# A change to a kernel

A Trainium2 kernel in raw Bass. Each change is traced through the code before it is run; then its result is given, and at the end why.

## The inputs

From the reference program:

~~~python
kernel_name = 'mk_audio_tower_d2_tok_audfeat512_r4_7933b7'
~~~

The reference program's inputs, by name, type and shape:

~~~text
x: float32 [8, 64, 256]
L0_tok_weight: float32 [128, 64, 9]
L0_tok_bias: float32 [128]
L0_attn_w_qkv: float32 [384, 128]
L0_attn_w_proj: float32 [128, 128]
L0_attn_b_proj: float32 [128]
L0_attn_paramR: float32 [1]
L0_ffn_Wg: float32 [128, 16]
L0_ffn_bg: float32 [16]
L0_ffn_We: float32 [16, 128, 128]
L0_ffn_be: float32 [16, 128]
L1_attn_Wq: float32 [512, 128]
L1_attn_Wk: float32 [512, 128]
L1_attn_Wv: float32 [512, 128]
L1_attn_Wo: float32 [128, 512]
L1_ffn_gate_w: float32 [128, 8]
L1_ffn_gate_b: float32 [8]
L1_ffn_w1: float32 [8, 128, 256]
L1_ffn_b1: float32 [8, 256]
L1_ffn_w2: float32 [8, 256, 128]
L1_ffn_b2: float32 [8, 128]
~~~

## The kernel

This version passes the check below. Parts that the changes do not touch are left out, as marked.

~~~python
from contextlib import ExitStack
import numpy as np
import concourse.bass as bass
from concourse import mybir
ALU = mybir.AluOpType
ACT = mybir.ActivationFunctionType
AX = mybir.AxisListType
F32 = mybir.dt.float32
BF16 = mybir.dt.bfloat16
U32 = mybir.dt.uint32
STOP = 99
P = 128
B, CIN, L = 8, 64, 256
C, TAPS, PAD = 128, 9, 4
NT = B * L // P
H, DH = 8, 16
NHEAD = B * H
NPIECE = 3
KROWS = NPIECE * DH
QROW = 64
ROWS = QROW + NPIECE
CHUNK = 2 * L
NCHUNK = DH // 2
GUARD = 1e-7
RANGE_SCALE = 2.0 ** 62
EXP_EVEN = 0x7F000000
EXP_FLIP = 0x7F800000
ATTN_EPS = 1e-6
LN_EPS = 1e-5
MAGIC = 1.5 * 2.0 ** 23
PI = float(np.float32(np.pi))
HALF_PI = float(np.nextafter(np.float32(np.pi / 2), np.float32(0)))
E0 = 16
H1, D1 = 8, 64
INNER = H1 * D1
E1, F1 = 8, 256
NG = 4
def build(nc, x, conv_w, conv_b, w_qk, w_v, w_proj, b_proj, param_r, gate0_w, gate0_b, exp0_w, exp0_b,
          wq1, wk1, wv1, wo1, gate1_w, gate1_b, w1, b1, w2, b2, neg_mask, ident_in, out):
    with ExitStack() as ctx:
        def sb(name, shape, dt=F32):
            return ctx.enter_context(nc.sbuf_tensor(name, shape, dt))
        def sem(name):
            return ctx.enter_context(nc.semaphore(name))
        bank = [ctx.enter_context(nc.psum_tensor(f"bank{i}", [P, 512], F32)) for i in range(8)]
        q_dram = nc.dram_tensor("q_pieces", [NPIECE, 2, NHEAD, DH * L], BF16, kind="Internal").ap()
        k_dram = nc.dram_tensor("k_pieces", [NPIECE, NHEAD, DH, 2, L], BF16, kind="Internal").ap()
        ident = sb("ident", [P, P])
# ... lines 49 to 80 left out
        qk = sb("qk", [P, 2, 2, B * L])
        rest = sb("rest", [P, 2, B * L])
        piece = [[sb(f"piece{p}_{s}", [P, 2, B * L], BF16) for s in range(2)] for p in range(2)]
        k_op = [sb(f"k_op{i}", [P, 2, L], BF16) for i in range(2)]
        q_op = [sb(f"q_op{i}", [P, 2, DH * L], BF16) for i in range(2)]
        num = sb("num", [P, CHUNK])
        den = sb("den", [P, CHUNK])
        scale_f = sb("scale_f", [P, CHUNK])
        num_f = sb("num_f", [P, L])
        den_f = sb("den_f", [P, L])
        rec_f = sb("rec_f", [P, L])
        ratio = [sb(f"ratio{i}", [P, L]) for i in range(2)]
        score2 = sb("score2", [P, L])
        weight4 = [sb(f"weight4_{i}", [P, 2, L]) for i in range(2)]
# ... lines 95 to 130 left out
        LNC = [0]
        def ln_math(dve, nth):
            def step(ins):
                LNC[0] += 1
                ins.then_inc(ln_chain, 1)
                dve.wait_ge(ln_chain, LNC[0])
# ... lines 137 to 144 left out
            step(nc.vector.tensor_scalar(v2, v, 1.0 / C, LN_EPS, ALU.mult, ALU.add))
            nc.vector.scalar_tensor_tensor(var, d2, 0.25, v2, ALU.mult, ALU.add).then_inc(ln_var, 1)
            dve.wait_ge(ln_std, nth + 1)
            step(nc.vector.reciprocal(y, sd))
# ... lines 149 to 152 left out
        def ln_sqrt(act, nth):
            act.wait_ge(ln_var, nth + 1)
            nc.scalar.activation(ln[:, 8, :], ln[:, 7, :], ACT.Sqrt).then_inc(ln_std, 1)
        class Turn:
            def __init__(self, name):
                self.norm_ready = sem(name + "_norm_ready")
                self.norm_used = sem(name + "_norm_used")
                self.turned = sem(name + "_turned")
                self.copied = sem(name + "_copied")
                self.t_used = sem(name + "_t_used")
        t2, t5, t6, t7, t8 = (Turn(f"t{n}") for n in (2, 5, 6, 7, 8))
        qkv_done = sem("qkv_done"); qk_taken = sem("qk_taken"); v_taken = sem("v_taken")
        red = sem("red"); hi_done = sem("hi_done"); sub_done = sem("sub_done"); piece_out = [sem(f"piece_out{n}") for n in range(2 * NPIECE)]
        op_in = [sem(f"op_in{i}") for i in range(2)]; op_free = sem("op_free"); op_zero = sem("op_zero"); op_one = sem("op_one"); op_mask = sem("op_mask")
        mm_num = sem("mm_num"); mm_den = sem("mm_den"); sin_done = sem("sin_done")
        num_used = sem("num_used"); den_used = sem("den_used"); fold = sem("fold")
        ratio_ready = sem("ratio_ready"); sq_done = sem("sq_done"); w4_ready = sem("w4_ready")
        av_done = sem("av_done"); av_copied = sem("av_copied")
        o_chain = sem("o_chain"); proj_done = sem("proj_done"); proj_taken = sem("proj_taken"); h_sum = sem("h_sum")
# ... lines 172 to 180 left out
        wp_ready = sem("wp_ready"); wp_turned = sem("wp_turned"); wp_copied = sem("wp_copied")
        b2_done = sem("b2_done"); h_done = sem("h_done"); hid_ready = sem("hid_ready")
        e_done = sem("e_done"); e_sum = sem("e_sum"); out_done = sem("out_done"); wp_zero = sem("wp_zero")
        nW = [0, 0, 0]
        block = ctx.enter_context(nc.Block())
        @block.sync
        def _(sp):
            def load(dst, src, s, k):
                sp.dma_start(dst, src).then_inc(s, 16)
                nW[k] += 16
            cw = conv_w[0:8].rearrange("(j two) c o -> two c j o", two=2)
            load(conv_w_sb[0:CIN, 0:4, :], cw[0], s_w, 0)
            load(conv_w_sb[CIN:P, 0:4, :], cw[1], s_w, 0)
            load(conv_w_sb[0:CIN, 4, :], conv_w[8], s_w, 0)
            load(conv_b_sb[:, :], conv_b.rearrange("(a n) -> a n", a=1).to_broadcast([P, C]), s_w, 0)
            sp.wait_ge(x_clear, 2)
            with sp.Fori(0, B // 2) as it:
                for j in range(2):
                    sp.wait_ge(x_free, it * 2 + j + 1)
                    src = x[bass.ds(it * 2 + j, 1)].rearrange("a c l -> (a c) l")
                    sp.dma_start(xs[j][0:CIN, PAD:PAD + L], src).then_inc(x_in[j], 16)
                    sp.dma_start(xs[j][CIN:P, PAD - 1:PAD - 1 + L], src).then_inc(x_in[j], 16)
            sp.wait_ge(op_zero, 4)
            for j in range(2):
                for s in range(2):
                    sp.dma_start(q_op[j][0:KROWS, s, :], neg_mask).then_inc(op_mask, 16)
            for n in range(2 * NPIECE if STOP >= 3 else 0):
                p, s = n // 2, n % 2
                sp.wait_ge(hi_done, n + 1)
                t = piece[p % 2][s]
                sp.dma_start(q_dram[p, s].rearrange("(b g) (d t) -> (g d) b t", g=H, d=DH),
                             t[:, 0, :].rearrange("p (b t) -> p b t", b=B)).then_inc(piece_out[n], 16)
                sp.dma_start(k_dram[p, :, :, s, :].rearrange("(b g) d t -> (g d) b t", g=H),
                             t[:, 1, :].rearrange("p (b t) -> p b t", b=B)).then_inc(piece_out[n], 16)
            for n in range(2 * NPIECE if STOP >= 3 else 0):
                sp.wait_ge(piece_out[n], 32)
            with sp.Fori(0, NHEAD // 2 if STOP >= 4 else 1) as it:
                for j in range(2 if STOP >= 4 else 0):
                    i = it * 2 + j
                    sp.wait_ge(op_free, i + 1)
                    sp.dma_start(k_op[j][0:KROWS, :, :].rearrange("r s t -> r (s t)"),
                                 k_dram[:, bass.ds(i, 1)].rearrange("p i d s t -> p (i d) (s t)")).then_inc(op_in[j], 16)
                    sp.dma_start(q_op[j][QROW:QROW + NPIECE, :, :],
                                 q_dram[:, :, bass.ds(i, 1), :].rearrange("p s i n -> p s (i n)")).then_inc(op_in[j], 16)
            sp.wait_ge(g_idx, 1) if STOP >= 6 else None
            sp.dma_start(idx_row[0:1, :], idx0[:, 0:1]).then_inc(g_row, 16) if STOP >= 6 else None
            sp.wait_ge(g_row, 16) if STOP >= 6 else None
            with sp.Fori(0, B // 2 if STOP >= 6 else 1) as it:
                for j in range(2 if STOP >= 6 else 0):
                    sp.wait_ge(y_sum, it * 4 + (2 * j + 1))
                    e = sp.value_load(idx_row[0:1, bass.ds(it * 2 + j, 1)], min_val=0, max_val=E0 - 1)
                    sp.dma_start(w_sel[j][:, :], exp0_w[bass.ds(e, 1)].rearrange("a d o -> (a d) o")).then_inc(g_in[j], 16)
                    sp.dma_start(b_sel[j][:, :], exp0_b[bass.ds(e, 1), :].to_broadcast([P, C])).then_inc(g_in[j], 16)
            sp.wait_ge(e_sum, 1)
            sp.dma_start(out.rearrange("b (u p) c -> p (b u) c", p=P), h[:, :, :]).then_inc(out_done, 16)
            sp.wait_ge(out_done, 16)
        @block.gpsimd
        def _(pool):
            for j in range(2):
                nc.gpsimd.memset(xs[j][:, :], 0.0).then_inc(x_clear, 1)
            nc.gpsimd.memset(v_ext[:, :, :, :], 1.0).then_inc(v_set, 1)
            nc.gpsimd.memset(ones[:, :], 1.0).then_inc(s_ones, 1)
            for j in range(2):
                nc.gpsimd.memset(k_op[j][:, :, :], 0.0).then_inc(op_zero, 1)
                nc.gpsimd.memset(q_op[j][:, :, :], 0.0).then_inc(op_zero, 1)
            pool.wait_ge(op_zero, 4)
            for j in range(2):
                nc.gpsimd.memset(k_op[j][QROW:QROW + NPIECE, :, :], 1.0).then_inc(op_one, 1)
            pool.wait_ge(op_one, 2)
            nc.gpsimd.memset(w_pad[:, :, :], 0.0).then_inc(wp_zero, 1)
            nc.gpsimd.iota(iota[:, :, :], pattern=[[0, NT], [1, E1]], base=0, channel_multiplier=0,
                           allow_small_or_imprecise_dtypes=True).then_inc(r_iota, 1)
        @block.scalar
        def _(act):
            def load(dst, src, s, k):
                act.dma_start(dst, src).then_inc(s, 16)
                nW[k] += 16
            load(ident[:, :], ident_in, s_w2, 1)
# ... lines 259 to 283 left out
            with act.Fori(0, B // 2) as it:
# ... lines 285 to 288 left out
                for j in range(2):
                    act.wait_ge(qkv_done, it * 4 + 2 * j + 1)
                    nc.scalar.activation(qk[:, 1, :, bass.ds((it * 2 + j) * L, L)],
                                         bank[2 + j][:, :].rearrange("p (s t) -> p s t", s=2),
                                         ACT.Copy, scale=r_col[:, 0:1]).then_inc(qk_taken, 1)
            for n in range(2 * NPIECE):
                p, s = n // 2, n % 2
                src = [[qk[:, 0], qk[:, 1]], [rest, qk[:, 0]], [rest, qk[:, 0]]]
                if p == 0:
                    act.wait_ge(red, 4) if s == 0 else act.wait_ge(qk_taken, B + 1)
                else:
                    act.wait_ge(sub_done, n - 1)
# ... lines 301 to 303 left out
                in_ = (qk[:, s] if p == 0 else (rest[:, :, :] if s == 0 else qk[:, 0]))
                nc.scalar.copy(dst[:, :, :], in_).then_inc(hi_done, 1)
            if STOP <= 3:
                return
            act.wait_ge(s_rpow, 4)
            act.sem_inc(sq_done, 2)
            act.sem_inc(av_copied, 2)
            def squares(u_wait, i_wait, j, kt):
                act.wait_ge(ratio_ready, u_wait + 1)
                act.wait_ge(w4_ready, u_wait)
                nc.scalar.activation(score2[:, :], ratio[kt][:, :], ACT.Square,
                                     scale=r_pow[:, 3:4]).then_inc(sq_done, 1)
                act.wait_ge(sq_done, u_wait + 3)
                act.wait_ge(av_done, i_wait + 1)
                nc.scalar.activation(weight4[j][:, kt, :], score2[:, :], ACT.Square).then_inc(w4_ready, 1)
            def copy_av(i, j):
                act.wait_ge(av_done, i + 3)
                nc.scalar.copy(o_raw[:, bass.ds(i, 1), :, :].rearrange("p i u d -> p (i u d)"),
                               bank[6 + j][:, 0:2 * (DH + 1)]).then_inc(av_copied, 1)
            def sines(i, kt, c0, c1):
                for c in range(c0, c1):
                    act.wait_ge(mm_num, i * 16 + (kt * NCHUNK + c + 1))
                    a = bank[c % 4]
                    nc.scalar.activation(a[:, :], a[:, :], ACT.Sin).then_inc(sin_done, 1)
            def act_head(i, j, first):
                sines(i, 0, 0, 4)
                if not first:
                    squares(i * 2 - 1, i - 1, 1 - j, 1)
                sines(i, 0, 4, 8)
                sines(i, 1, 0, 4)
                squares(i * 2, i, j, 0)
                if not first:
                    copy_av(i - 1, 1 - j)
                sines(i, 1, 4, 8)
            act_head(0, 0, True)
            with act.Fori(0, NHEAD // 2 - 1) as it:
                act_head(it * 2 + 1, 1, False)
                act_head(it * 2 + 2, 0, False)
            act_head(NHEAD - 1, 1, False)
            squares(2 * NHEAD - 1, NHEAD - 1, 1, 1)
            copy_av(NHEAD - 1, 1)
            if STOP <= 4:
                return
# ... lines 347 to 358 left out
            act.wait_ge(g_chain, 3)
            nc.scalar.activation(ex0[:, :], lg0[:, :], ACT.Exp, bias=sm0[:, 1:2], accum_out=sm0[:, 2:3]).then_inc(g_act, 1)
            with act.Fori(0, B // 2) as it:
                for j in range(2):
# ... lines 363 to 396 left out
            with act.Fori(0, NG) as g:
                for n in range(2 * E1):
                    act.wait_ge(h_done, g * 16 + n + 1)
                    act.wait_ge(e_done, g * 8 + (n // 2 + 1))
                    nc.scalar.activation(hid[n % 4][:, :], bank[n % 2][:, :], ACT.Relu,
                                         bias=b1_sb[:, n:n + 1]).then_inc(hid_ready, 1)
        @block.vector
        def _(dve):
            dve.sem_inc(conv_taken, 4)
            for s in (v_taken, proj_taken, y_taken, o_norm, wo_sum, pt_copied, l_taken, fold):
                dve.sem_inc(s, 1)
            dve.wait_ge(s_w, nW[0])
            with dve.Fori(0, B // 2) as it:
                for k in range(4):
                    n = it * 4 + k
                    dve.wait_ge(conv_done, n + 1)
                    nc.vector.tensor_tensor(h[:, bass.ds(n, 1), :].rearrange("p a c -> p (a c)"), bank[k][:, 0:C],
                                            conv_b_sb[:, :], ALU.add).then_inc(conv_taken, 1)
                    dve.wait_ge(conv_taken, n + 5)
                    nc.vector.bn_stats(stats[:, bass.ds(n, 1), :].rearrange("p a s -> p (a s)"),
# ... lines 417 to 421 left out
            def normalise(n, k, turn):
                dve.wait_ge(turn.norm_used, n + 1)
                nc.vector.tensor_scalar(norm[k][:, :], h[:, bass.ds(n, 1), :].rearrange("p a c -> p (a c)"),
                                        mean[:, bass.ds(n, 1)], rstd[:, bass.ds(n, 1)],
                                        ALU.subtract, ALU.mult).then_inc(turn.norm_ready, 1)
# ... lines 427 to 442 left out
            dve.wait_ge(qk_taken, B + 1)
            nc.vector.tensor_scalar(rest[:, :, :], qk[:, 1], 1.0 / PI, MAGIC, ALU.mult, ALU.add).then_inc(red, 1)
            dve.wait_ge(red, 1)
            nc.vector.tensor_scalar(rest[:, :, :], rest[:, :, :], MAGIC, -PI, ALU.subtract, ALU.mult).then_inc(red, 1)
            dve.wait_ge(red, 2)
            nc.vector.tensor_tensor(qk[:, 0], qk[:, 1], rest[:, :, :], ALU.add).then_inc(red, 1)
            dve.wait_ge(red, 3)
            nc.vector.tensor_scalar(qk[:, 0], qk[:, 0], HALF_PI, -HALF_PI, ALU.min, ALU.max).then_inc(red, 1)
            dve.wait_ge(red, 4)
            dve.wait_ge(hi_done, 1)
            nc.vector.tensor_tensor(rest[:, :, :], qk[:, 0], piece[0][0][:, :, :], ALU.subtract).then_inc(sub_done, 1)
            dve.wait_ge(hi_done, 2)
            dve.wait_ge(sub_done, 1)
            nc.vector.tensor_tensor(qk[:, 0], qk[:, 1], piece[0][1][:, :, :], ALU.subtract).then_inc(sub_done, 1)
            dve.wait_ge(hi_done, 3)
            nc.vector.tensor_tensor(rest[:, :, :], rest[:, :, :], piece[1][0][:, :, :], ALU.subtract).then_inc(sub_done, 1)
            dve.wait_ge(hi_done, 4)
            dve.wait_ge(sub_done, 2)
            nc.vector.tensor_tensor(qk[:, 0], qk[:, 0], piece[1][1][:, :, :], ALU.subtract).then_inc(sub_done, 1)
            if STOP <= 3:
                dve.sem_inc(e_sum, 1)
                return
            dve.sem_inc(num_used, 4)
            dve.sem_inc(den_used, 2)
            with dve.Fori(0, NHEAD // 2) as it:
                for j in range(2):
                    for kt in range(2):
                        u = it * 4 + (2 * j + kt)
                        n0 = it * 32 + (2 * j + kt) * NCHUNK
                        for c in range(NCHUNK):
                            dve.wait_ge(sin_done, n0 + (c + 1))
                            if c == 0:
                                dve.wait_ge(fold, u * 6 + 1)
                                nc.vector.tensor_scalar(num[:, :], bank[c % 4][:, :], GUARD, RANGE_SCALE,
                                                        ALU.add, ALU.mult).then_inc(num_used, 1)
                            else:
                                dve.wait_ge(num_used, n0 + (c + 4))
                                nc.vector.scalar_tensor_tensor(num[:, :], bank[c % 4][:, :], GUARD, num[:, :],
                                                               ALU.add, ALU.mult).then_inc(num_used, 1)
                            dve.wait_ge(mm_den, n0 + (c + 1))
                            if c == 0:
                                nc.vector.tensor_scalar(den[:, :], bank[4 + c % 2][:, :], GUARD, RANGE_SCALE,
                                                        ALU.add, ALU.mult).then_inc(den_used, 1)
                            else:
                                dve.wait_ge(den_used, n0 + (c + 2))
                                nc.vector.scalar_tensor_tensor(den[:, :], bank[4 + c % 2][:, :], GUARD, den[:, :],
                                                               ALU.add, ALU.mult).then_inc(den_used, 1)
                        dve.wait_ge(den_used, n0 + (NCHUNK + 2))
                        nc.vector.tensor_scalar(scale_f[:, :].bitcast(U32), den[:, :].bitcast(U32), EXP_EVEN, EXP_FLIP,
                                                ALU.bitwise_and, ALU.bitwise_xor).then_inc(fold, 1)
                        dve.wait_ge(fold, u * 6 + 2)
                        nc.vector.tensor_tensor(den[:, :], den[:, :], scale_f[:, :], ALU.mult).then_inc(fold, 1)
                        dve.wait_ge(num_used, n0 + (NCHUNK + 4))
                        nc.vector.tensor_tensor(num[:, :], num[:, :], scale_f[:, :], ALU.mult).then_inc(fold, 1)
                        dve.wait_ge(fold, u * 6 + 3)
                        nc.vector.tensor_tensor(den_f[:, :], den[:, 0:L], den[:, L:2 * L], ALU.mult).then_inc(fold, 1)
                        dve.wait_ge(fold, u * 6 + 4)
                        nc.vector.tensor_tensor(num_f[:, :], num[:, 0:L], num[:, L:2 * L], ALU.mult).then_inc(fold, 1)
                        dve.wait_ge(fold, u * 6 + 5)
                        nc.vector.reciprocal(rec_f[:, :], den_f[:, :]).then_inc(fold, 1)
                        dve.wait_ge(fold, u * 6 + 7)
                        dve.wait_ge(sq_done, u + 1)
                        nc.vector.tensor_tensor(ratio[kt][:, :], num_f[:, :], rec_f[:, :], ALU.mult).then_inc(ratio_ready, 1)
            if STOP <= 4:
                dve.sem_inc(e_sum, 1)
                return
            dve.wait_ge(av_copied, NHEAD + 2)
            nc.vector.tensor_scalar(o_den[:, :, :], o_raw[:, :, :, DH], ATTN_EPS, None, ALU.add).then_inc(o_chain, 1)
            dve.wait_ge(o_chain, 1)
            nc.vector.reciprocal(o_rec[:, :, :], o_den[:, :, :]).then_inc(o_chain, 1)
            dve.wait_ge(o_chain, 2)
            dve.wait_ge(s_late, nW[2])
# ... lines 515 to 592 left out
                def maxima(m):
                    dve.wait_ge(s_done, b * 16 + (m + 1))
                    nc.vector.tensor_reduce(neg_max[:, m:m + 1], bank[4 + m % 2][:, 0:L], AX.X, ALU.max,
                                            negate=True).then_inc(s_max, 1)
                def copy_pt(m):
                    dve.wait_ge(pt_done, b * 16 + (m + 3))
                    dve.wait_ge(pv_done, b * 16 + (m + 1))
                    nc.vector.tensor_copy(prob_t[m % 2][:, :, :],
                                          bank[6 - 3 * (m % 2)][:, 0:L].rearrange("p (a t) -> p a t", a=2)
                                          ).then_inc(pt_copied, 1)
                def norm_o(u):
                    o_ps = bank[7] if u == 0 else bank[0]
                    dve.wait_ge(s_exp, b * 16 + (8 * (u + 1) + 1))
                    nc.vector.reciprocal(row_rec[:, 8 * u:8 * u + 8], row_sum[:, 8 * u:8 * u + 8]).then_inc(rr, 1)
                    dve.wait_ge(rr, b * 2 + (u + 1))
                    dve.wait_ge(pv_done, b * 16 + (8 * (u + 1) + 2))
                    dve.wait_ge(ot_done, b * 2 + (u + 1))
                    nc.vector.tensor_tensor(o1.rearrange("p (g d) -> p g d", g=H1),
                                            o_ps[:, :].rearrange("p (g d) -> p g d", g=H1),
                                            row_rec[:, 8 * u:8 * u + 8].unsqueeze(2).to_broadcast([P, H1, D1]),
                                            ALU.mult).then_inc(o_norm, 1)
                def add_wo(u):
                    hn = h[:, bass.ds(b * 2 + u, 1), :].rearrange("p a c -> p (a c)")
                    dve.wait_ge(wo_done, b * 2 + (u + 1))
                    dve.wait_ge(h_add, b * 2 + (u + 1))
                    nc.vector.tensor_tensor(hn, bank[2][:, 0:C], hn, ALU.add).then_inc(wo_sum, 1)
                    dve.wait_ge(wo_sum, b * 2 + (u + 2))
                    nc.vector.bn_stats(stats[:, bass.ds(b * 2 + u, 1), :].rearrange("p a s -> p (a s)"), hn).then_inc(stats_done, 1)
# ... lines 621 to 645 left out
            def step(ins):
                cnt[0] += 1
                ins.then_inc(r_chain, 1)
                dve.wait_ge(r_chain, cnt[0])
            def wide(a):
                return a.unsqueeze(2).to_broadcast([P, NT, E1])
# ... lines 652 to 696 left out
        def _(pe):
# ... lines 698 to 715 left out
            def turn(tile0, j, ks, t, dst=None):
                for u in range(2):
                    pe.wait_ge(t.norm_ready, tile0 + (u + 1))
                    nc.tensor.transpose(bank[j][:, u * P:(u + 1) * P], norm[ks + u][:, :], ident[:, :]).then_inc(t.turned, 1)
# ... lines 720 to 722 left out
            with pe.Fori(0, B // 2) as it:
# ... lines 724 to 728 left out
                for j in range(2):
                    pe.wait_ge(t2.copied, it * 2 + (j + 2))
                    pe.wait_ge(qk_taken, it * 2 + 1)
                    pe.wait_ge(v_taken, it * 4 + 1)
                    for s in range(2):
                        mm = nc.tensor.matmul(bank[2 + j][:, s * L:(s + 1) * L], w_qk_sb[:, s * C:(s + 1) * C],
                                              norm_t[j][:, :], start=True, stop=True)
                    mm.then_inc(qkv_done, 1)
                    for u in range(2):
                        mm = nc.tensor.matmul(bank[4 + j][:, u * C:(u + 1) * C], norm_t[j][:, u * P:(u + 1) * P],
                                              w_v_sb[:, :], start=True, stop=True)
                    mm.then_inc(qkv_done, 1)
                    pe.wait_ge(qkv_done, it * 4 + 2 * j + 2)
                    pe.sem_inc(t2.t_used, 1)
            if STOP <= 3:
                return
            pe.wait_ge(qk_taken, B + 1)
            pe.wait_ge(v_taken, NT + 1)
            pe.wait_ge(op_one, 2)
            pe.wait_ge(op_mask, 64)
            pe.sem_inc(op_free, 2)
            pe.sem_inc(av_done, 2)
            def chunks(i, j, kt, c0, c1):
                for c in range(c0, c1):
                    n = i * 16 + (kt * NCHUNK + c)
                    pe.wait_ge(num_used, n + 1)
                    nc.tensor.matmul(bank[c % 4][:, :], k_op[j][0:ROWS, 0, kt * P:(kt + 1) * P],
                                     q_op[j][0:ROWS, 0, c * CHUNK:(c + 1) * CHUNK], start=True, stop=True).then_inc(mm_num, 1)
                    pe.wait_ge(den_used, n + 1)
                    nc.tensor.matmul(bank[4 + c % 2][:, :], k_op[j][0:ROWS, 1, kt * P:(kt + 1) * P],
                                     q_op[j][0:ROWS, 1, c * CHUNK:(c + 1) * CHUNK], start=True, stop=True).then_inc(mm_den, 1)
            def attend(i, j):
                pe.wait_ge(w4_ready, i * 2 + 2)
                pe.wait_ge(av_copied, i + 1)
                for u in range(2):
                    for kt in range(2):
                        mm = nc.tensor.matmul(bank[6 + j][:, u * (DH + 1):(u + 1) * (DH + 1)],
                                              weight4[j][:, kt, u * P:(u + 1) * P],
                                              v_ext[:, bass.ds(i, 1), kt, :].rearrange("p a d -> p (a d)"),
                                              start=(kt == 0), stop=(kt == 1))
                mm.then_inc(av_done, 1)
            def pe_head(i, wait_in, j, first):
                pe.wait_ge(op_in[j], wait_in)
                chunks(i, j, 0, 0, 8)
                chunks(i, j, 1, 0, 4)
                if not first:
                    attend(i - 1, 1 - j)
                chunks(i, j, 1, 4, 8)
                pe.wait_ge(mm_den, i * 16 + 16)
                pe.sem_inc(op_free, 1)
            pe_head(0, 32, 0, True)
            with pe.Fori(0, NHEAD // 2 - 1) as it:
                pe_head(it * 2 + 1, it * 32 + 32, 1, False)
                pe_head(it * 2 + 2, it * 32 + 64, 0, False)
            pe_head(NHEAD - 1, 32 * (NHEAD // 2), 1, False)
            attend(NHEAD - 1, 1)
            if STOP <= 4:
                return
# ... lines 787 to 789 left out
            with pe.Fori(0, B // 2) as it:
# ... lines 791 to 795 left out
                for j in range(2):
                    pe.wait_ge(t5.copied, it * 2 + (j + 2))
                    for u in range(2):
                        pe.wait_ge(proj_taken, it * 4 + 1)
                        nc.tensor.matmul(bank[2 + 2 * j + u][:, 0:C], norm_t[j][:, u * P:(u + 1) * P],
                                         w_proj_sb[:, :], start=True, stop=True).then_inc(proj_done, 1)
                    pe.wait_ge(proj_done, it * 4 + 2 * j + 2)
                    pe.sem_inc(t5.t_used, 1)
# ... lines 804 to 857 left out
                def logits(m):
                    u, g = m // 8, m % 8
                    r = D1 * (g % 2)
                    pe.wait_ge(s_exp, b * 16 + m) if m else None
                    nc.tensor.matmul(bank[4 + m % 2][:, 0:L], q1[r:r + D1, g // 2, u * P:(u + 1) * P],
                                     k1[r:r + D1, g // 2, :], start=True, stop=True).then_inc(s_done, 1)
                def turn_prob(m):
                    pe.wait_ge(s_exp, b * 16 + (m + 2))
                    pe.wait_ge(pt_copied, b * 16 + m) if m else None
                    for a in range(2):
                        mm = nc.tensor.transpose(bank[6 - 3 * (m % 2)][:, a * P:(a + 1) * P],
                                                 prob[m % 2][:, a * P:(a + 1) * P], ident[:, :])
                    mm.then_inc(pt_done, 1)
                def values(m):
                    u, g = m // 8, m % 8
                    o_ps = bank[7] if u == 0 else bank[0]
                    pe.wait_ge(pt_copied, b * 16 + (m + 2))
                    if m == 0:
                        pe.wait_ge(o_norm, b * 2 + 1)
                    for a in range(2):
                        mm = nc.tensor.matmul(o_ps[:, g * D1:(g + 1) * D1], prob_t[m % 2][:, a, :],
                                              v1[:, a, g * D1:(g + 1) * D1], start=(a == 0), stop=(a == 1))
                    mm.then_inc(pv_done, 1)
                def project(u):
                    pe.wait_ge(o_norm, b * 2 + (u + 2))
                    for a in range(4):
                        mm = nc.tensor.transpose(bank[1][:, a * P:(a + 1) * P], o1[:, a * P:(a + 1) * P], ident[:, :])
                    mm.then_inc(ot_done, 1)
                    pe.wait_ge(ot_copied, b * 2 + (u + 1))
                    pe.wait_ge(wo_sum, b * 2 + (u + 1))
                    for a in range(4):
                        mm = nc.tensor.matmul(bank[2][:, 0:C], o1_t[:, a, :], wo1_sb[:, a, :], start=(a == 0), stop=(a == 3))
                    mm.then_inc(wo_done, 1)
# ... lines 891 to 933 left out
                def hidden(e):
                    for f in range(2):
                        n = 2 * e + f
                        pe.wait_ge(hid_ready, g * 16 + n) if n else None
                        nc.tensor.matmul(bank[n % 2][:, :], w1_sb[:, e, f * P:(f + 1) * P],
                                         all_t[:, bass.ds(g * 512, 512)], start=True, stop=True).then_inc(h_done, 1)
                def second(e):
                    pe.wait_ge(hid_ready, g * 16 + (2 * e + 3))
                    pe.wait_ge(y_taken, g * 32 + (NT + 4 * (e - 1) + 1))
                    for t in range(4):
                        for f in range(2):
                            mm = nc.tensor.matmul(bank[2 + e % 2][:, t * C:(t + 1) * C],
                                                  hid[(2 * e + f) % 4][:, t * P:(t + 1) * P], w2_sb[:, 2 * e + f, :],
                                                  start=(f == 0), stop=(f == 1))
                    mm.then_inc(e_done, 1)
# ... lines 949 to 953 left out
_ORDER = ["x", "conv_w", "conv_b", "w_qk", "w_v", "w_proj", "b_proj", "param_r", "gate0_w", "gate0_b", "exp0_w",
          "exp0_b", "wq1", "wk1", "wv1", "wo1", "gate1_w", "gate1_b", "w1", "b1", "w2", "b2", "neg_mask", "ident_in"]
def kernel(x, L0_tok_weight, L0_tok_bias, L0_attn_w_qkv, L0_attn_w_proj, L0_attn_b_proj, L0_attn_paramR, L0_ffn_Wg,
# ... lines 957 to 974 left out
    for name in _ORDER:
        a = np.ascontiguousarray(data[name])
        arrays[f"in_{name}"] = a
        args.append(nc.dram_tensor(f"in_{name}", a.shape, mybir.dt.from_np(a.dtype), kind="ExternalInput").ap())
    args.append(nc.dram_tensor("out_0", (B, L, C), F32, kind="ExternalOutput").ap())
# ... lines 980 to 983 left out
~~~

## The check

Each version is built for the chip and then run in the instruction-level simulator with its race detector on. The run must end, and the outputs must be finite and agree with the reference within bounds. A version can fail by a data race, a semaphore race, a deadlock, NaN or inf, wrong values, a read of memory that it has not written, or a refusal by the build. The simulator fills memory that was never written with NaN and refuses most reads of bytes that still belong to an earlier tile.

## Change 1, to the kernel above

~~~diff
--- before.py
+++ after.py
@@ -19,10 +19,12 @@
 KROWS = NPIECE * DH
 QROW = 64
 ROWS = QROW + NPIECE
-CHUNK = 2 * L
-NCHUNK = DH // 2
+LANES = 4
+CHUNK = LANES * L
+NCHUNK = DH // LANES
+NUNIT = 2 * NHEAD
 GUARD = 1e-7
-RANGE_SCALE = 2.0 ** 62
+LANE_SCALE = 2.0 ** 31
 EXP_EVEN = 0x7F000000
 EXP_FLIP = 0x7F800000
 ATTN_EPS = 1e-6
@@ -42,7 +44,8 @@
             return ctx.enter_context(nc.sbuf_tensor(name, shape, dt))
         def sem(name):
             return ctx.enter_context(nc.semaphore(name))
-        bank = [ctx.enter_context(nc.psum_tensor(f"bank{i}", [P, 512], F32)) for i in range(8)]
+        pair = [ctx.enter_context(nc.psum_tensor(f"pair{i}", [P, 1024], F32)) for i in range(4)]
+        bank = [pair[i // 2][:, (i % 2) * 512:(i % 2 + 1) * 512] for i in range(8)]
         q_dram = nc.dram_tensor("q_pieces", [NPIECE, 2, NHEAD, DH * L], BF16, kind="Internal").ap()
         k_dram = nc.dram_tensor("k_pieces", [NPIECE, NHEAD, DH, 2, L], BF16, kind="Internal").ap()
         ident = sb("ident", [P, P])
@@ -83,9 +86,13 @@
         piece = [[sb(f"piece{p}_{s}", [P, 2, B * L], BF16) for s in range(2)] for p in range(2)]
         k_op = [sb(f"k_op{i}", [P, 2, L], BF16) for i in range(2)]
         q_op = [sb(f"q_op{i}", [P, 2, DH * L], BF16) for i in range(2)]
-        num = sb("num", [P, CHUNK])
-        den = sb("den", [P, CHUNK])
-        scale_f = sb("scale_f", [P, CHUNK])
+        num = [rest[:, 0, i * CHUNK:(i + 1) * CHUNK] for i in range(2)]
+        den = [rest[:, 1, i * CHUNK:(i + 1) * CHUNK] for i in range(2)]
+        first_sin = qk[:, 0, 0, 0:CHUNK]
+        guard_col = sb("guard_col", [P, 1])
+        num8 = qk[:, 0, 1, 0:2 * L]
+        den8 = qk[:, 0, 1, 2 * L:4 * L]
+        scale_f = sb("scale_f", [P, 2 * L])
         num_f = sb("num_f", [P, L])
         den_f = sb("den_f", [P, L])
         rec_f = sb("rec_f", [P, L])
@@ -165,7 +172,11 @@
         red = sem("red"); hi_done = sem("hi_done"); sub_done = sem("sub_done"); piece_out = [sem(f"piece_out{n}") for n in range(2 * NPIECE)]
         op_in = [sem(f"op_in{i}") for i in range(2)]; op_free = sem("op_free"); op_zero = sem("op_zero"); op_one = sem("op_one"); op_mask = sem("op_mask")
         mm_num = sem("mm_num"); mm_den = sem("mm_den"); sin_done = sem("sin_done")
-        num_used = sem("num_used"); den_used = sem("den_used"); fold = sem("fold")
+        num_used = sem("num_used"); den_used = sem("den_used")
+        den_first = sem("den_first"); num_first = sem("num_first"); first_turn = sem("first_turn"); guard_set = sem("guard_set")
+        den8_done = sem("den8_done"); num8_done = sem("num8_done"); scale_done = sem("scale_done")
+        den_scaled = sem("den_scaled"); num_scaled = sem("num_scaled"); den_f_done = sem("den_f_done")
+        num_f_done = sem("num_f_done"); rec_done = sem("rec_done")
         ratio_ready = sem("ratio_ready"); sq_done = sem("sq_done"); w4_ready = sem("w4_ready")
         av_done = sem("av_done"); av_copied = sem("av_copied")
         o_chain = sem("o_chain"); proj_done = sem("proj_done"); proj_taken = sem("proj_taken"); h_sum = sem("h_sum")
@@ -181,6 +192,9 @@
         wp_ready = sem("wp_ready"); wp_turned = sem("wp_turned"); wp_copied = sem("wp_copied")
         b2_done = sem("b2_done"); h_done = sem("h_done"); hid_ready = sem("hid_ready")
         e_done = sem("e_done"); e_sum = sem("e_sum"); out_done = sem("out_done"); wp_zero = sem("wp_zero")
+        def wait(eng, s, value):
+            if not isinstance(value, int) or value > 0:
+                eng.wait_ge(s, value)
         nW = [0, 0, 0]
         block = ctx.enter_context(nc.Block())
         @block.sync
@@ -248,8 +262,50 @@
                 nc.gpsimd.memset(k_op[j][QROW:QROW + NPIECE, :, :], 1.0).then_inc(op_one, 1)
             pool.wait_ge(op_one, 2)
             nc.gpsimd.memset(w_pad[:, :, :], 0.0).then_inc(wp_zero, 1)
+            nc.gpsimd.memset(guard_col[:, :], GUARD * LANE_SCALE).then_inc(guard_set, 1)
             nc.gpsimd.iota(iota[:, :, :], pattern=[[0, NT], [1, E1]], base=0, channel_multiplier=0,
                            allow_small_or_imprecise_dtypes=True).then_inc(r_iota, 1)
+            if STOP <= 3:
+                return
+            def first_factor(u, par):
+                pool.wait_ge(sin_done, u * NCHUNK + 1)
+                pool.sem_inc(first_turn, 1)
+                nc.gpsimd.tensor_scalar(num[par], first_sin, GUARD, LANE_SCALE,
+                                        ALU.add, ALU.mult).then_inc(num_first, 1)
+            def half(dst, src, n):
+                return nc.gpsimd.tensor_tensor(dst, src[:, 0:n], src[:, n:2 * n], ALU.mult)
+            def quotient(u, par, next_u):
+                pool.wait_ge(den_used, u * 3 + 3)
+                half(den8[:, :], den[par], 2 * L).then_inc(den8_done, 1)
+                pool.wait_ge(num_used, u * 3 + 3)
+                half(num8[:, :], num[par], 2 * L).then_inc(num8_done, 1)
+                pool.wait_ge(scale_done, u + 1)
+                pool.wait_ge(den8_done, u + 1)
+                nc.gpsimd.tensor_tensor(den8[:, :], den8[:, :], scale_f[:, :], ALU.mult).then_inc(den_scaled, 1)
+                pool.wait_ge(num8_done, u + 1)
+                nc.gpsimd.tensor_tensor(num8[:, :], num8[:, :], scale_f[:, :], ALU.mult).then_inc(num_scaled, 1)
+                pool.wait_ge(den_scaled, u + 1)
+                wait(pool, rec_done, u)
+                half(den_f[:, :], den8, L).then_inc(den_f_done, 1)
+                pool.wait_ge(num_scaled, u + 1)
+                half(num_f[:, :], num8, L).then_inc(num_f_done, 1)
+                if next_u is not None:
+                    first_factor(next_u, 1 - par)
+                pool.wait_ge(num_f_done, u + 1)
+                pool.wait_ge(rec_done, u + 1)
+                wait(pool, sq_done, u - 1)
+                nc.gpsimd.tensor_tensor(ratio[par][:, :], num_f[:, :], rec_f[:, :], ALU.mult).then_inc(ratio_ready, 1)
+            first_factor(0, 0)
+            first_factor(1, 1)
+            for k in range(1, 4):
+                quotient(k - 1, (k - 1) % 2, k + 1)
+            with pool.Fori(1, NUNIT // 4 - 1) as it:
+                for k in range(4):
+                    quotient(it * 4 + (k - 1), (k - 1) % 2, it * 4 + (k + 1))
+            for k in range(4):
+                u = NUNIT - 4 + k
+                quotient(u - 1, (u - 1) % 2, u + 1 if u + 1 < NUNIT else None)
+            quotient(NUNIT - 1, 1, None)
         @block.scalar
         def _(act):
             def load(dst, src, s, k):
@@ -306,41 +362,44 @@
             if STOP <= 3:
                 return
             act.wait_ge(s_rpow, 4)
-            act.sem_inc(sq_done, 2)
+            act.wait_ge(guard_set, 1)
             act.sem_inc(av_copied, 2)
-            def squares(u_wait, i_wait, j, kt):
-                act.wait_ge(ratio_ready, u_wait + 1)
-                act.wait_ge(w4_ready, u_wait)
-                nc.scalar.activation(score2[:, :], ratio[kt][:, :], ACT.Square,
+            def squares(u, i, par, j):
+                act.wait_ge(ratio_ready, u + 1)
+                nc.scalar.activation(score2[:, :], ratio[par][:, :], ACT.Square,
                                      scale=r_pow[:, 3:4]).then_inc(sq_done, 1)
-                act.wait_ge(sq_done, u_wait + 3)
-                act.wait_ge(av_done, i_wait + 1)
-                nc.scalar.activation(weight4[j][:, kt, :], score2[:, :], ACT.Square).then_inc(w4_ready, 1)
+                act.wait_ge(sq_done, u + 1)
+                act.wait_ge(av_done, i)
+                nc.scalar.activation(weight4[j][:, par, :], score2[:, :], ACT.Square).then_inc(w4_ready, 1)
             def copy_av(i, j):
-                act.wait_ge(av_done, i + 3)
+                act.wait_ge(av_done, i + 2)
                 nc.scalar.copy(o_raw[:, bass.ds(i, 1), :, :].rearrange("p i u d -> p (i u d)"),
                                bank[6 + j][:, 0:2 * (DH + 1)]).then_inc(av_copied, 1)
-            def sines(i, kt, c0, c1):
-                for c in range(c0, c1):
-                    act.wait_ge(mm_num, i * 16 + (kt * NCHUNK + c + 1))
-                    a = bank[c % 4]
+            def act_slot(q, k, early):
+                u, i, par = q * 4 + k, q * 2 + k // 2, k % 2
+                act.wait_ge(mm_num, u * NCHUNK + 1)
+                wait(act, num_first, u)
+                nc.scalar.activation(first_sin, pair[0][:, :], ACT.Sin).then_inc(sin_done, 1)
+                act.wait_ge(mm_den, u * NCHUNK + 1)
+                wait(act, den8_done, u - 1)
+                nc.scalar.activation(den[par], pair[2][:, :], ACT.Identity, bias=guard_col[:, 0:1],
+                                     scale=LANE_SCALE).then_inc(den_first, 1)
+                for c in range(1, NCHUNK):
+                    act.wait_ge(mm_num, u * NCHUNK + (c + 1))
+                    a = pair[c % 2]
                     nc.scalar.activation(a[:, :], a[:, :], ACT.Sin).then_inc(sin_done, 1)
-            def act_head(i, j, first):
-                sines(i, 0, 0, 4)
-                if not first:
-                    squares(i * 2 - 1, i - 1, 1 - j, 1)
-                sines(i, 0, 4, 8)
-                sines(i, 1, 0, 4)
-                squares(i * 2, i, j, 0)
-                if not first:
-                    copy_av(i - 1, 1 - j)
-                sines(i, 1, 4, 8)
-            act_head(0, 0, True)
-            with act.Fori(0, NHEAD // 2 - 1) as it:
-                act_head(it * 2 + 1, 1, False)
-                act_head(it * 2 + 2, 0, False)
-            act_head(NHEAD - 1, 1, False)
-            squares(2 * NHEAD - 1, NHEAD - 1, 1, 1)
+                    if c == 1 and not (early and k < 2):
+                        squares(u - 2, i - 1, par, (k // 2 + 1) % 2)
+                    if c == 2 and par == 1 and not early:
+                        copy_av(i - 2, k // 2)
+            for k in range(4):
+                act_slot(0, k, True)
+            with act.Fori(1, NUNIT // 4) as it:
+                for k in range(4):
+                    act_slot(it, k, False)
+            squares(NUNIT - 2, NHEAD - 1, 0, 1)
+            copy_av(NHEAD - 2, 0)
+            squares(NUNIT - 1, NHEAD - 1, 1, 1)
             copy_av(NHEAD - 1, 1)
             if STOP <= 4:
                 return
@@ -403,7 +462,7 @@
         @block.vector
         def _(dve):
             dve.sem_inc(conv_taken, 4)
-            for s in (v_taken, proj_taken, y_taken, o_norm, wo_sum, pt_copied, l_taken, fold):
+            for s in (v_taken, proj_taken, y_taken, o_norm, wo_sum, pt_copied, l_taken):
                 dve.sem_inc(s, 1)
             dve.wait_ge(s_w, nW[0])
             with dve.Fori(0, B // 2) as it:
@@ -462,47 +521,36 @@
             if STOP <= 3:
                 dve.sem_inc(e_sum, 1)
                 return
-            dve.sem_inc(num_used, 4)
-            dve.sem_inc(den_used, 2)
-            with dve.Fori(0, NHEAD // 2) as it:
-                for j in range(2):
-                    for kt in range(2):
-                        u = it * 4 + (2 * j + kt)
-                        n0 = it * 32 + (2 * j + kt) * NCHUNK
-                        for c in range(NCHUNK):
-                            dve.wait_ge(sin_done, n0 + (c + 1))
-                            if c == 0:
-                                dve.wait_ge(fold, u * 6 + 1)
-                                nc.vector.tensor_scalar(num[:, :], bank[c % 4][:, :], GUARD, RANGE_SCALE,
-                                                        ALU.add, ALU.mult).then_inc(num_used, 1)
-                            else:
-                                dve.wait_ge(num_used, n0 + (c + 4))
-                                nc.vector.scalar_tensor_tensor(num[:, :], bank[c % 4][:, :], GUARD, num[:, :],
-                                                               ALU.add, ALU.mult).then_inc(num_used, 1)
-                            dve.wait_ge(mm_den, n0 + (c + 1))
-                            if c == 0:
-                                nc.vector.tensor_scalar(den[:, :], bank[4 + c % 2][:, :], GUARD, RANGE_SCALE,
-                                                        ALU.add, ALU.mult).then_inc(den_used, 1)
-                            else:
-                                dve.wait_ge(den_used, n0 + (c + 2))
-                                nc.vector.scalar_tensor_tensor(den[:, :], bank[4 + c % 2][:, :], GUARD, den[:, :],
-                                                               ALU.add, ALU.mult).then_inc(den_used, 1)
-                        dve.wait_ge(den_used, n0 + (NCHUNK + 2))
-                        nc.vector.tensor_scalar(scale_f[:, :].bitcast(U32), den[:, :].bitcast(U32), EXP_EVEN, EXP_FLIP,
-                                                ALU.bitwise_and, ALU.bitwise_xor).then_inc(fold, 1)
-                        dve.wait_ge(fold, u * 6 + 2)
-                        nc.vector.tensor_tensor(den[:, :], den[:, :], scale_f[:, :], ALU.mult).then_inc(fold, 1)
-                        dve.wait_ge(num_used, n0 + (NCHUNK + 4))
-                        nc.vector.tensor_tensor(num[:, :], num[:, :], scale_f[:, :], ALU.mult).then_inc(fold, 1)
-                        dve.wait_ge(fold, u * 6 + 3)
-                        nc.vector.tensor_tensor(den_f[:, :], den[:, 0:L], den[:, L:2 * L], ALU.mult).then_inc(fold, 1)
-                        dve.wait_ge(fold, u * 6 + 4)
-                        nc.vector.tensor_tensor(num_f[:, :], num[:, 0:L], num[:, L:2 * L], ALU.mult).then_inc(fold, 1)
-                        dve.wait_ge(fold, u * 6 + 5)
-                        nc.vector.reciprocal(rec_f[:, :], den_f[:, :]).then_inc(fold, 1)
-                        dve.wait_ge(fold, u * 6 + 7)
-                        dve.wait_ge(sq_done, u + 1)
-                        nc.vector.tensor_tensor(ratio[kt][:, :], num_f[:, :], rec_f[:, :], ALU.mult).then_inc(ratio_ready, 1)
+            def scale_and_divide(u, part):
+                if part == 0:
+                    dve.wait_ge(den8_done, u + 1)
+                    wait(dve, num_scaled, u)
+                    nc.vector.tensor_scalar(scale_f[:, :].bitcast(U32), den8[:, :].bitcast(U32), EXP_EVEN, EXP_FLIP,
+                                            ALU.bitwise_and, ALU.bitwise_xor).then_inc(scale_done, 1)
+                else:
+                    dve.wait_ge(den_f_done, u + 1)
+                    wait(dve, ratio_ready, u)
+                    nc.vector.reciprocal(rec_f[:, :], den_f[:, :]).then_inc(rec_done, 1)
+            def dve_slot(q, k, early):
+                u, par = q * 4 + k, k % 2
+                for c in range(1, NCHUNK):
+                    dve.wait_ge(sin_done, u * NCHUNK + (c + 1))
+                    dve.wait_ge(num_first, u + 1) if c == 1 else dve.wait_ge(num_used, u * 3 + (c - 1))
+                    nc.vector.scalar_tensor_tensor(num[par], pair[c % 2][:, :], GUARD, num[par],
+                                                   ALU.add, ALU.mult).then_inc(num_used, 1)
+                    dve.wait_ge(mm_den, u * NCHUNK + (c + 1))
+                    dve.wait_ge(den_first, u + 1) if c == 1 else dve.wait_ge(den_used, u * 3 + (c - 1))
+                    nc.vector.scalar_tensor_tensor(den[par], pair[2][:, :], GUARD, den[par],
+                                                   ALU.add, ALU.mult).then_inc(den_used, 1)
+                    if c != 2 and not (early and k == 0):
+                        scale_and_divide(u - 1, 0 if c == 1 else 1)
+            for k in range(4):
+                dve_slot(0, k, True)
+            with dve.Fori(1, NUNIT // 4) as it:
+                for k in range(4):
+                    dve_slot(it, k, False)
+            scale_and_divide(NUNIT - 1, 0)
+            scale_and_divide(NUNIT - 1, 1)
             if STOP <= 4:
                 dve.sem_inc(e_sum, 1)
                 return
@@ -747,16 +795,13 @@
             pe.wait_ge(op_one, 2)
             pe.wait_ge(op_mask, 64)
             pe.sem_inc(op_free, 2)
-            pe.sem_inc(av_done, 2)
-            def chunks(i, j, kt, c0, c1):
-                for c in range(c0, c1):
-                    n = i * 16 + (kt * NCHUNK + c)
-                    pe.wait_ge(num_used, n + 1)
-                    nc.tensor.matmul(bank[c % 4][:, :], k_op[j][0:ROWS, 0, kt * P:(kt + 1) * P],
-                                     q_op[j][0:ROWS, 0, c * CHUNK:(c + 1) * CHUNK], start=True, stop=True).then_inc(mm_num, 1)
-                    pe.wait_ge(den_used, n + 1)
-                    nc.tensor.matmul(bank[4 + c % 2][:, :], k_op[j][0:ROWS, 1, kt * P:(kt + 1) * P],
-                                     q_op[j][0:ROWS, 1, c * CHUNK:(c + 1) * CHUNK], start=True, stop=True).then_inc(mm_den, 1)
+            pe.sem_inc(av_done, 1)
+            def products(a, j, par, s, c):
+                for t in range(2):
+                    col = c * CHUNK + t * 512
+                    mm = nc.tensor.matmul(pair[a][:, t * 512:(t + 1) * 512], k_op[j][0:ROWS, s, par * P:(par + 1) * P],
+                                          q_op[j][0:ROWS, s, col:col + 512], start=True, stop=True)
+                return mm
             def attend(i, j):
                 pe.wait_ge(w4_ready, i * 2 + 2)
                 pe.wait_ge(av_copied, i + 1)
@@ -767,20 +812,28 @@
                                               v_ext[:, bass.ds(i, 1), kt, :].rearrange("p a d -> p (a d)"),
                                               start=(kt == 0), stop=(kt == 1))
                 mm.then_inc(av_done, 1)
-            def pe_head(i, wait_in, j, first):
-                pe.wait_ge(op_in[j], wait_in)
-                chunks(i, j, 0, 0, 8)
-                chunks(i, j, 1, 0, 4)
-                if not first:
-                    attend(i - 1, 1 - j)
-                chunks(i, j, 1, 4, 8)
-                pe.wait_ge(mm_den, i * 16 + 16)
-                pe.sem_inc(op_free, 1)
-            pe_head(0, 32, 0, True)
-            with pe.Fori(0, NHEAD // 2 - 1) as it:
-                pe_head(it * 2 + 1, it * 32 + 32, 1, False)
-                pe_head(it * 2 + 2, it * 32 + 64, 0, False)
-            pe_head(NHEAD - 1, 32 * (NHEAD // 2), 1, False)
+            def pe_slot(q, k, early):
+                u, i, j, par = q * 4 + k, q * 2 + k // 2, k // 2, k % 2
+                if par == 0:
+                    pe.wait_ge(op_in[j], q * 32 + 32)
+                num_free = [(num_used, u * 3 - 1), (num_used, u * 3), (sin_done, u * NCHUNK + 1), (num_used, u * 3 + 1)]
+                den_free = [(den_used, u * 3), (den_first, u + 1), (den_used, u * 3 + 1), (den_used, u * 3 + 2)]
+                for c in range(NCHUNK):
+                    wait(pe, *num_free[c])
+                    products(c % 2, j, par, 0, c).then_inc(mm_num, 1)
+                    wait(pe, *den_free[c])
+                    products(2, j, par, 1, c).then_inc(mm_den, 1)
+                    if c == 1 and par == 0 and not early:
+                        attend(i - 2, j)
+                if par == 1:
+                    pe.wait_ge(mm_den, u * NCHUNK + NCHUNK)
+                    pe.sem_inc(op_free, 1)
+            for k in range(4):
+                pe_slot(0, k, True)
+            with pe.Fori(1, NUNIT // 4) as it:
+                for k in range(4):
+                    pe_slot(it, k, False)
+            attend(NHEAD - 2, 0)
             attend(NHEAD - 1, 1)
             if STOP <= 4:
                 return
~~~

### Trace

1. Hunks in order.
- Constants: `LANES = 4`, CHUNK = 1024, NCHUNK = 4, NUNIT = 128, LANE_SCALE = 2^31.
- PSUM: four `pair` tensors of two banks, with `bank[i]` as slices of them.
- SBUF: `num[0..1]` and `den[0..1]` become views of `rest`; `first_sin`, `num8` and `den8` become views of `qk[:, 0]`; `guard_col` is new; `scale_f` is [P, 512].
- Semaphores: `fold` is replaced by one semaphore per step; a helper `wait` skips non-positive ints.
- Pool: memset of `guard_col`, then `first_factor` and `quotient`.
- ACT: `act_slot`, `squares`, `copy_av` with new offsets.
- DVE: `scale_and_divide`, `dve_slot`.
- PE: `products`, `pe_slot`; `attend` is moved; `av_done` gets a head start of 1.

2. PSUM shape. A pair is [P, 1024] fp32, 4 KiB, two banks. Each matmul in `products` writes 512 columns, `t * 512:(t + 1) * 512`, so it stays in one bank. ACT and DVE read a whole pair; the Trainium skill (Advanced Engine Details) states that TRN2 can read multiple PSUM banks with one instruction. Pool operands are SBUF only, so the ban on GpSimd touching PSUM is kept.

3. Are the aliases of `rest` and `qk[:, 0]` free before first use? The last readers are the `hi_done` copies on ACT, and the last DVE write is `sub_done` 4. SP issues the piece DMAs after `hi_done`, waits every `piece_out[n]` at 32, then loads operands into `k_op` and `q_op`, counted on `op_in`. PE waits `op_in[j]`, ACT's first Sin waits `mm_num`, Pool waits `sin_done`. Every new writer is behind that chain. SBUF use shrinks, since three [P, 512] or larger buffers go or stay and only a column is added.

4. Arithmetic. Each of four lanes holds four factors times 2^31. `half` to 512 columns gives eight factors times 2^62, as the earlier `num` with RANGE_SCALE had. For `den`, ACT computes scale * x + GUARD * LANE_SCALE, equal to (x + GUARD) * 2^31. `guard_set` is waited on by ACT before use.

5. PE against its PSUM readers. Pair 0 at c=0 waits `num_used` u*3-1, the previous unit's c=2 read; pair 1 at c=1 waits u*3, its c=3 read; pair 0 at c=2 waits `sin_done` u*4+1, the first Sin; pair 1 at c=3 waits u*3+1, the c=1 read. Pair 2 waits `den_used` u*3, `den_first` u+1, then u*3+1 and u*3+2. For u=1 these are 2, 3, 5, 4 and 3, 2, 4, 5. Every reuse has its reader ahead of it.

6. Which copy of `num` does each unit use? DVE: `u, par = q * 4 + k, k % 2`, so unit 0 uses num[0], unit 1 num[1], unit 2 num[0]. Pool start: `first_factor(0, 0)` and `first_factor(1, 1)` agree. Then `for k in range(1, 4): quotient(k - 1, (k - 1) % 2, k + 1)`: k=1 gives quotient(u=0, par=0, next_u=2). Inside it, `first_factor(next_u, 1 - par)` becomes first_factor(2, 1). Unit 2's first factor is written to num[1], although DVE will take it from num[0]. next_u is always u+2, which has the parity of u, so `1 - par` names the other unit's buffer. The Fori (`it * 4 + (k - 1)` with `it * 4 + (k + 1)`) and the tail (`u - 1` with `u + 1`) do the same.

7. Is unit 1 done with num[1] when that write starts? DVE unit 1 updates num[1] in place at c=1, 2, 3, making `num_used` 4, 5, 6. Before first_factor(2, 1), Pool has waited `den_used` 3, `num_used` 3, `scale_done` 1, and its own completions. It then waits `sin_done` 2*4+1 = 9. Sin number 9 waits `mm_num` 9 and `num_first` 2. PE's matmul for `mm_num` 9 waits `num_used` 2*3-1 = 5; just before it, PE waited `den_used` 5 for unit 1's last den product. Those cover DVE's c=2 operations of unit 1, not `num_used` 6.

8. Could another edge cover `num_used` 6? ACT's unit 1 Sins wait `mm_num` up to 8, and the c=3 product waits only `num_used` 4. `rec_done` 1 comes from DVE after c=3 of unit 1, but Pool waits for it below the `first_factor` call, and `wait(pool, rec_done, u)` with u=0 is skipped. `num_used` 6 is waited on only in quotient(1), later in Pool's stream. So DVE's read and write of num[1] at unit 1, c=3, and Pool's write of num[1] have nothing between them.

9. Does the same hold in a middle trip? For quotient(4), next 6: Pool writes num[1] after `sin_done` 25, which needs `num_used` 17; unit 5's c=3 update is `num_used` 18. `rec_done` waited above is 4, that is unit 3. The gap repeats. The last trip, next_u=127 from u=125, writes num[0] while unit 126 may be at c=3.

10. The values are wrong besides. DVE unit 2, c=1, waits `num_first` 3 and multiplies num[0], which still holds unit 0's full product. quotient(1) then halves num[1] after it received unit 2's first factor. So even a lucky schedule gives false ratios.

11. Could a stop come before this? Unit 0 and 1: `den8_done` 1 needs `den_used` 3, from DVE slot 0. DVE slot 1 c=1 then gives `scale_done` 1, Pool gives `den_f_done` 1 and reaches first_factor(2, 1). Sin 9 needs PE's unit 2 c=0 product, which DVE's c=2 of unit 1 frees, and `num_first` 2, which Pool gave in first_factor(1, 1). Nothing there depends on the blocked Pool, so the write is reached.

12. Other buffers. `first_sin` reuse waits `num_first` u; `den[par]` reuse waits `den8_done` u-1; `scale_f` waits `num_scaled` u; `den_f` waits `rec_done` u; `rec_f` waits `ratio_ready` u; `ratio[par]` waits `sq_done` u-1. `den` has no parity slip, since ACT and DVE both use k % 2. `weight4[j]` for head i waits `av_done` i, which with the head start of 1 is attend(i-2) complete. Each named semaphore has one incrementing engine apart from head starts made before use.

13. Weighing: the single fault is the buffer chosen by `first_factor(next_u, 1 - par)`. It is first met at unit 2, as an unordered Pool write against DVE's c=3 access to num[1]. The wrong numbers are certain too, but only show in a comparison at the end of a run, whereas the race detector meets the conflicting accesses during it. The forecast is a data race on `num[1]`.

Verdict before the run: it fails with a data race (chance of passing: 3 in 100).

### Result

The version failed with a data race.

~~~text
RaceCondition: Single-core race (core 0)
WRITE(rest) without proper synchronization with prior op WRITE(rest) which is DVE instruction #100, but this WRITE is only synchronized with DVE instructions through #99.
Prior Instruction I-1523 : DVE TensorScalarPtr wait:S[num_used]>=5 out=[dt.float32@rest_set+1024:[[4096, 128], [1, 1024]]] in=[dt.float32@pair1_set:[[1024, 128], [1, 1024]], 0.0000001, dt.float32@rest_set+1024:[[4096, 128], [1, 1024]]] op0=AluOpType.add reverse0=False op1=AluOpType.mult reverse1=False apply_transpose=False is_tensor_scalar_addr=False is_scalar_tensor_tensor=True is_tensor_tensor_scan=False negate_second_output=False  update:S[num_used]++1
Current Instruction I-257 :  PL TensorScalarPtr out=[dt.float32@rest_set+1024:[[4096, 128], [1, 1024]]] in=[dt.float32@qk_set:[[8192, 128], [1, 1024]], 0.0000001, 2147483648] op0=AluOpType.add reverse0=False op1=AluOpType.mult reverse1=False apply_transpose=False is_tensor_scalar_addr=False is_scalar_tensor_tensor=False is_tensor_tensor_scan=False negate_second_output=False  update:S[num_first]++1
~~~

## Trying a fix

Steps 6 to 8 found this fault. I-257 is Pool's `first_factor(2, 1)`, writing `rest` at +1024, which is num[1]; I-1523 is unit 1's c=3 DVE update, DVE #100, waiting `num_used` 5. The wrong buffer comes from `1 - par`.

~~~diff
--- before.py
+++ after.py
@@ -291,5 +291,5 @@
                 half(num_f[:, :], num8, L).then_inc(num_f_done, 1)
                 if next_u is not None:
-                    first_factor(next_u, 1 - par)
+                    first_factor(next_u, par)
                 pool.wait_ge(num_f_done, u + 1)
                 pool.wait_ge(rec_done, u + 1)
~~~

Unit u+2 shares u's parity, so DVE finds its factor where it looks. Before writing num[par], Pool has waited `num_used` u*3+3 for DVE's last update and `num8_done` u+1 for its own last read. No wait or count moves. What remains is a second fault hidden so far, such as `num_f` or `score2` reused behind same-engine reads without a wait of their own; queue order should cover those. Chance of passing: 92 in 100.

The patched version failed with a data race.

~~~text
RaceCondition: Single-core race (core 0)
WRITE(score2) without proper synchronization with prior op READ(score2) which is Activation instruction #1000, but this WRITE is only synchronized with Activation instructions through #999.
Prior Instruction I-845 : ACT Activation wait:S[av_done]>=63 out=[dt.float32@weight4_1_set:[[512, 128], [1, 256]]] in=[dt.float32@score2_set:[[256, 128], [1, 256]], 0, 1, 0] func=ActivationFunctionType.Square  update:S[w4_ready]++1
Current Instruction I-849 : ACT Activation wait:S[ratio_ready]>=128 out=[dt.float32@score2_set:[[256, 128], [1, 256]]] in=[dt.float32@ratio1_set:[[256, 128], [1, 256]], 0, dt.float32@r_pow_set+3:[[4, 128], [1, 1]], 0] func=ActivationFunctionType.Square  update:S[sq_done]++1
~~~

### A second try, on top of the first

The first fault is gone; another that it hid now shows. I-845, ACT #1000, is `squares(NUNIT - 2, ...)` reading `score2`; I-849 is `squares(NUNIT - 1, ...)` overwriting it after `ratio_ready` 128. The order reaches only #999. In the loops the c=2 Sin follows `squares`; DVE waits for it, PE waits for that `num_used`, and the next slot's first Sin waits on PE, so the read is covered. The tail has only `copy_av` between the two, and no later ACT completion comes back. The change dropped `act.wait_ge(w4_ready, u_wait)`. The repair must order each `score2` write after the previous read: `w4_ready` u counts exactly the squares of units 0 to u-1. Placed in `squares`, it serves both tail calls and the loop; `wait` skips u=0.

~~~diff
--- before.py
+++ after.py
@@ -367,4 +367,5 @@
             def squares(u, i, par, j):
                 act.wait_ge(ratio_ready, u + 1)
+                wait(act, w4_ready, u)
                 nc.scalar.activation(score2[:, :], ratio[par][:, :], ACT.Square,
                                      scale=r_pow[:, 3:4]).then_inc(sq_done, 1)
~~~

For unit 127 the wait is `w4_ready` 127, which I-845 itself supplies, so the overwrite follows its read. The count comes from earlier ACT instructions, so no deadlock is added. By `ratio_ready` 128 Pool had finished its quotients without a report. What remains is the last `attend` and `copy_av`, whose counts of 128, 64 and 65 agree, the left-out stages and the final comparison. Chance of passing: 88 in 100.

The patched version passed the check.

The pass confirms both hunks together; the second hunk was never run without the first, and the patched version was not run on a chip. The patch cures both faults. In the slots the new wait repeats existing order; in the tail it adds the order that was missing between the two `squares` calls. The first forecast's "queue order should cover those" is false for `score2`; `num_f` is covered by the `num_scaled` u+1 wait.

## Why change 1 failed

The deciding rule, that a write to bytes another engine still updates needs a semaphore between the two, comes from the first message; the Trainium skill (The Big Picture) also calls unsynced concurrent access a real hazard. Before the change, DVE alone wrote and read `num`, in a chain of `num_used` and `fold` waits.

The second message gives a further rule: in this check, a write after a read on one engine such as ACT must also be ordered by a wait, direct or through a chain, or by an explicit drain. The wait on `w4_ready` at `u_wait` had protected `score2`.

A chip would be harmed by the first fault: DVE's unit 2 multiplies `num[0]`, which never received its first factor, so the values are wrong on any schedule. The runs do not show whether the second would harm one.

The trace in hindsight. The forecast was right. Step 6 decided it, with step 7 giving the missing order; the first message confirms the pair and the bound after c=2.

Step 8 is false in "`num_used` 6 is waited on only in quotient(1)": PE also waits it, u*3 = 6, before unit 2's c=1 product. That product gives `mm_num` 10, which Sin 9 does not need, so the gap stays.

Step 13 is false in "the single fault": with the buffer mended, the run failed on `score2` in the tail. Step 12 listed the reused buffers and passed over `score2`, whose wait in `squares` the change had dropped. The patched version, with that order restored, passed.

The wrong values of step 10 were not run to a comparison.

To carry over. When a change double-buffers by parity and one engine prefetches two units ahead, compute the buffer index for the first trip on each engine: u and u + 2 share a buffer. List also the waits that a rewritten helper loses, and check the tail calls, where the loop's other waits no longer stand in for them.
